# A change to a kernel

A Trainium2 kernel in raw Bass. Each change is traced through the code before it is run; then its result is given, and at the end why.

## The inputs

From the reference program:

~~~python
kernel_name = 'mk_gps_d2_gnn_r16_37ac4c'
~~~

The reference program's inputs, by name, type and shape:

~~~text
x: float32 [3125, 256]
src: int32 [103125]
dst: int32 [103125]
edge_type_8: int32 [103125]
L0_gnn_theta_w: float32 [256, 256]
L0_gnn_theta_b: float32 [256]
L0_gnn_phi_w: float32 [256, 256]
L0_gnn_phi_b: float32 [256]
L0_mix_W_qkv: float32 [256, 768]
L0_mix_b_qkv: float32 [768]
L0_mix_W_out: float32 [256, 256]
L0_mix_b_out: float32 [256]
L0_ffn_Wr: float32 [256, 8]
L0_ffn_br: float32 [8]
L0_ffn_W1: float32 [8, 256, 512]
L0_ffn_b1: float32 [8, 512]
L0_ffn_W2: float32 [8, 512, 256]
L0_ffn_b2: float32 [8, 256]
L0_ffn_gamma: float32 [256]
L0_ffn_beta: float32 [256]
L1_gnn_basis: float32 [4, 256, 256]
L1_gnn_comp: float32 [8, 4]
L1_gnn_loop_w: float32 [256, 256]
L1_gnn_h_bias: float32 [256]
L1_gnn_ln_gamma: float32 [256]
L1_gnn_ln_beta: float32 [256]
L1_mix_W_qkv: float32 [256, 384]
L1_mix_W_out: float32 [128, 256]
L1_mix_b_out: float32 [256]
L1_ffn_gamma: float32 [256]
L1_ffn_beta: float32 [256]
L1_ffn_Wr: float32 [256, 8]
L1_ffn_br: float32 [8]
L1_ffn_W1: float32 [8, 256, 512]
L1_ffn_b1: float32 [8, 512]
L1_ffn_W2: float32 [8, 512, 256]
L1_ffn_b2: float32 [8, 256]
~~~

## The kernel

This version passes the check below. Parts that the changes do not touch are left out, as marked.

~~~python
import concourse.bass as bass
from concourse import mybir
from contextlib import ExitStack
F32 = mybir.dt.float32
I32 = mybir.dt.int32
U32 = mybir.dt.uint32
ALU = mybir.AluOpType
ACT = mybir.ActivationFunctionType
AX = mybir.AxisListType.X
N, D = 3125, 256
NODE_P, NT = 125, 25
GRP = 5
NG = NT // GRP
# ... lines 14 to 29 left out
LN_EPS = 1e-5
assert NODE_P * NT == N and LANES * STEPS > EDGES and TAIL == RING // 2 and SLOT_BLOCKS % TURN == 0
class Own:
    def __init__(self, eng, sem):
        self.eng, self.sem, self.done = eng, sem, 0
    def step(self, ins):
        ins.then_inc(self.sem, 1)
        self.done = self.done + 1
    def settle(self):
        self.eng.wait_ge(self.sem, self.done)
    def link(self, ins):
        self.step(ins)
        self.settle()
    def loop(self, i, start, per):
        self.base, self.per = self.done, per
        self.done = (i - start) * per + self.base
    def left(self, turns):
        self.done = self.base + turns * self.per
def free(g, u, slots):
    before = slots if u >= slots else GRP - max(w for w in range(GRP) if w % slots == u) + u
    return g * GRP + u + 1 + GRP - before
class Names:
# ... lines 52 to 68 stand in the diff
    ident_zero, ident_done, consts = sem("ident_zero"), sem("ident_done"), sem("consts")
    stats_asks, stats_gives = sem("stats_asks"), sem("stats_gives")
    xs_ready, xs_free, xt_psum, xt_free, xt_copied = (sem(n) for n in ("xs_ready", "xs_free", "xt_psum", "xt_free", "xt_copied"))
    b_psum, b_free, b_stored = sem("b_psum"), sem("b_free"), sem("b_stored")
    wdiff, edge_diag, edge_rows, lanes_of = sem("wdiff"), sem("edge_diag"), sem("edge_rows"), sem("lanes_of")
    dstf_ready, dstf_stored, cnt_used = sem("dstf_ready"), sem("dstf_stored"), sem("cnt_used")
    P = NODE_P
    PS, A = K.PS, K.arena
# ... lines 77 to 83 left out
    with nc.Block() as block:
        @block.sync
        def _(sp):
            sp.dma_start(dsti, K.in_dst).then_inc(loaded_e, 16)
            for g in range(NG):
                tiles = slice(g * GRP, (g + 1) * GRP)
                sp.dma_start(K.X[:P, tiles, :], K.in_x.rearrange("(p t) d -> p t d", t=NT)[:, tiles, :]).then_inc(loaded_x[g], 16)
# ... lines 91 to 99 left out
        def _(pool):
# ... lines 101 to 108 left out
            nc.gpsimd.memset(K.eps[:], LN_EPS).then_inc(consts, 1)
# ... lines 110 to 118 left out
        def _(act):
            act.wait_ge(stats_asks, 1)
            nc.scalar.activation(K.std[:P], K.t3[:P], ACT.Sqrt).then_inc(stats_gives, 1)
            act.sem_inc(xt_free, GRP)
            act.sem_inc(b_free, GRP)
            with act.Fori(0, NG) as g:
                for u in range(GRP):
                    hold(act, K, xt_psum, g * GRP + u + 1)
                    nc.scalar.copy(K.xTs[:, u], K.pT(u)).then_inc(xt_copied, 1)
                    nc.scalar.copy(K.XT[:, :, bass.ds((g * GRP + u) * P, P)], K.pT(u)).then_inc(xt_free, 1)
# ... lines 129 to 132 left out
        def _(pe):
# ... lines 134 to 139 left out
            with pe.Fori(0, NG) as g:
                for u in range(GRP):
                    pe.wait_ge(xs_ready, g * GRP + u + 1)
                    pe.wait_ge(xt_free, free(g, u, 4))
                    for k in range(DK):
                        last = nc.tensor.transpose(K.pT(u)[:, k, :], K.xs[:P, u, k * 128:(k + 1) * 128], K.ident[:P, :P])
                    last.then_inc(xt_psum, 1)
# ... lines 147 to 153 left out
        def _(v):
            own = K.own_v = Own(v, K.dve_own)
            v.wait_ge(loaded_e, 16)
            own.link(nc.vector.tensor_copy(dstf[:], dsti))
            v.sem_inc(dstf_ready, 1)
# ... lines 159 to 170 left out
            nc.vector.tensor_tensor(K.wB[:], K.wphi[:], K.wtheta[:], ALU.subtract).then_inc(wdiff, 1)
            for g in range(NG):
                v.wait_ge(loaded_x[g], 16)
                for t in range(g * GRP, (g + 1) * GRP):
                    own.step(nc.vector.bn_stats(K.S[:P, t, :], K.X[:P, t, :]))
            own.settle()
            norm_stats(nc, K, v, own, stats_asks, stats_gives)
            with v.Fori(0, NG) as g:
                normalise(K, nc, v, g, xt_free, xs_ready)
# ... lines 180 to 204 left out
def end_rows(nc, K, own):
    t2, t3 = K.t2[:NODE_P], K.t3[:NODE_P]
    own.link(nc.vector.tensor_tensor(t3, K.cnt_lt[:NODE_P], K.cnt_le[:NODE_P], ALU.is_equal))
    own.link(nc.vector.tensor_scalar(t2, K.cnt_le[:NODE_P], -1.0, float(EMPTY + 1), ALU.mult, ALU.add))
    own.link(nc.vector.tensor_tensor(t2, t2, t3, ALU.mult))
    own.link(nc.vector.scalar_tensor_tensor(t2, K.cnt_le[:NODE_P], -1.0, t2, ALU.add, ALU.add))
    own.link(nc.vector.tensor_copy(K.end_i[:NODE_P], t2))
# ... lines 212 to 219 left out
def gather_rounds(eng, one):
    one(0, RING, True)
    with eng.Fori(1, ROUNDS) as i:
# ... lines 223 to 230 left out
def gather_sync(nc, K, sp, L):
    def one(i, steps, first):
# ... lines 233 to 239 left out
def gather_pool(nc, K, pool, L):
    def one(i, steps, first):
        for s in range(steps):
            if s % (RING // 2) == 0:
                hold(pool, K, L.index_staged[s // (RING // 2)], i * 16 + 16)
            if s % HB == 0 and not first:
                hold(pool, K, L.written[s // HB], i * 16)
                hold(pool, K, L.folded, (i - 1) * RING + s + HB + 1)
            if first and s == RING - 1:
# ... lines 249 to 253 left out
def gather_fold(nc, K, v, L, i, steps, first, beside=None):
    for s in range(steps):
        hold(v, K, K.landed[s], i * 16 + 16 + L.base[s])
        if not (first and s == 0):
# ... lines 258 to 263 left out
CARRY_SEMS = "trail_up scanned trail_back first_landed fixed neutral_set neutral_stored".split()
# ... lines 265 to 274 left out
def carry_vector(nc, K, v, own, L, c):
    own.link(nc.vector.memset(K.neutral[:], L.neutral))
    v.sem_inc(c.neutral_set, 1)
# ... lines 278 to 287 left out
def carry_pool(nc, K, pool, L, c):
# ... lines 289 to 294 left out
    pool.sem_inc(c.first_landed, 1)
# ... lines 296 to 309 left out
def gather0_mix0(nc, K, sem):
# ... lines 311 to 319 left out
    P, PS, A = NODE_P, K.PS, K.arena
    K2 = A[:P, 0:NT * D].rearrange("p (t d) -> p t d", d=D)
    K.dst_part = K2
# ... lines 323 to 331 left out
    K.KVW = KVW = piece(DK * D).rearrange("p (k n) -> p k n", k=DK)
    K.wE = wE = piece(DK * 512).rearrange("p (k n) -> p k n", k=DK)
    kvT = piece(DK * D).rearrange("p (k n) -> p k n", k=DK)
    K.trail = piece(DK * (1 + LANES)).rearrange("p (k n) -> p k n", k=DK)
    K.rowE = piece(512)[0:1, :]
# ... lines 337 to 345 left out
    with nc.Block() as block:
# ... lines 347 to 362 left out
        def _(act):
            act.sem_inc(qk_free, GRP)
            act.sem_inc(q2T_free, GRP)
            act.sem_inc(v_free, GRP)
            with act.Fori(0, NG) as g:
                for u in range(GRP):
                    nc.scalar.copy(K.xTs[:, u], K.XT[:, :, bass.ds((g * GRP + u) * P, P)]).then_inc(x_staged, 1)
# ... lines 370 to 385 left out
            nc.scalar.activation(K.std[:P], K.q4sum[:P], ACT.Sqrt).then_inc(roots, 1)
            act.wait_ge(r_ready, 1)
            with act.Fori(0, NG) as g:
                for u in range(GRP):
                    nc.scalar.copy(K.xTs[:, u], K.XT[:, :, bass.ds((g * GRP + u) * P, P)]).then_inc(x_staged, 1)
# ... lines 391 to 399 left out
            nc.scalar.activation(K.nrm[:, 2:4], K.nrm[:, 0:2], ACT.Sqrt).then_inc(norm_root, 1)
            act.wait_ge(acc_free, NT + GRP)
            act.sem_inc(ae_free, GRP)
            with act.Fori(0, NG) as g:
                for u in range(GRP):
# ... lines 405 to 408 left out
                    nc.scalar.copy(K.xTs[:, u], K.XT[:, :, cols]).then_inc(x_staged, 1)
                    nc.scalar.copy(K.ys[:, u, 0:DK * P].rearrange("p (k n) -> p k n", k=DK), K.Q2T[:, :, cols]).then_inc(q_staged, 1)
                for u in range(GRP):
                    t = g * GRP + u
                    hold(act, K, mix_added, t + 1)
                    nc.scalar.copy(tile_of(K.dst_part, t), PS[:P, u, 0:D]).then_inc(ae_free, 1)
        @block.tensor
        def _(pe):
            pe.wait_ge(centred, 1)
            with pe.Fori(0, NG) as g:
                for u in range(GRP):
                    t = g * GRP + u
                    pe.wait_ge(x_staged, t + 1)
# ... lines 422 to 433 left out
            pe.sem_inc(acc_free, GRP)
            for bank in (5, 6):
                nc.tensor.matmul(PS[:, bank, :], K.zeros[:, 0:128], wqk[:, 0, :], start=True, stop=False)
            with pe.Fori(0, NG) as g:
                for u in range(GRP):
                    t = g * GRP + u
                    pe.wait_ge(x_staged, t + 1 + NT)
# ... lines 441 to 468 left out
            with pe.Fori(0, NG) as g:
                for u in range(GRP):
                    t = g * GRP + u
                    pe.wait_ge(x_staged, t + 1 + 2 * NT)
# ... lines 473 to 486 left out
        def _(v):
            own = K.own_v
            own.eng = v
# ... lines 490 to 501 left out
            v.sem_inc(centred, 1)
# ... lines 503 to 506 left out
            nc.vector.reciprocal(K.kscale[:P], K.kscale[:P]).then_inc(r_ready, 1)
            own.link(nc.vector.tensor_scalar(K.q2sum[:P], K.q2sum[:P], 1e-7, None, ALU.add))
            own.link(nc.vector.reciprocal(K.q2sum[:P], K.q2sum[:P]))
            own.link(nc.vector.tensor_tensor(K.t1[:P], K.std[:P], K.q2sum[:P], ALU.mult))
            own.link(nc.vector.tensor_scalar(K.t1[:P], K.t1[:P], 1e-12, None, ALU.max))
            own.link(nc.vector.reciprocal(K.t1[:P], K.t1[:P]))
            own.link(nc.vector.scalar_tensor_tensor(K.qscale[:P], K.q2sum[:P], N ** -0.5, K.t1[:P], ALU.mult, ALU.mult))
# ... lines 514 to 520 left out
            own.link(nc.vector.reciprocal(K.nrm[:, 2:4], K.nrm[:, 2:4]))
# ... lines 522 to 528 left out
            v.sem_inc(end_weights, 1)
            v.sem_inc(p1_free, GRP)
            with v.Fori(0, NG) as g:
                def constant_part(s):
                    u, X = s // 3, K.X[:P]
                    if s % 3 == 0 and u < GRP:
                        t = g * GRP + u
                        v.wait_ge(ae_psum, t + 1)
                        nc.vector.tensor_tensor(tile_of(X, t), tile_of(X, t), PS[:P, u, D:2 * D], ALU.add).then_inc(mix_added, 1)
                def attention_part(s):
                    u, X = s // 3, K.X[:P]
                    if s % 3 == 0 and u < GRP:
# ... lines 541 to 543 left out
                        nc.vector.scalar_tensor_tensor(tile_of(X, t), PS[:P, 5 + u % 3, 0:D], col(K.qscale, t), tile_of(X, t),
# ... lines 545 to 553 left out
def gather_ends(nc, K, pool, m_used):
    for t in range(NT):
# ... lines 556 to 558 left out
        nc.gpsimd.indirect_dma_start(K.G[:NODE_P, u, :], None, K.hist,
                                     bass.IndirectOffsetOnAxis(ap=K.end_i[:NODE_P, t:t + 1], axis=0)
# ... lines 561 to 564 left out
def tile_of(buf, t):
    return buf[:, bass.ds(t, 1), :].rearrange("p a d -> p (a d)")
def col(buf, t):
    return buf[:NODE_P, bass.ds(t, 1)]
def ends0(nc, K, sem):
    m_used, summed = sem("e0_m_used"), sem("e0_summed")
    P, G, X = NODE_P, K.G, K.X[:NODE_P]
    base = list(K.landed_total)
    with nc.Block() as block:
# ... lines 574 to 577 left out
        def _(v):
            own = K.own_v
            own.eng = v
            with v.Fori(0, NG) as g:
                own.loop(g, 0, GRP)
                for u in range(GRP):
                    t = g * GRP + u
                    hold(v, K, K.landed[u], g * 16 + 16 + base[u])
                    nc.vector.tensor_tensor(K.xs[:P, u], G[:P, u, :], tile_of(K.dst_part, t), ALU.add).then_inc(m_used, 1)
                for u in range(GRP):
                    t = g * GRP + u
                    hold(v, K, m_used, t + 1)
                    nc.vector.scalar_tensor_tensor(tile_of(X, t), K.xs[:P, u], 0.0, tile_of(X, t), ALU.max, ALU.add).then_inc(summed, 1)
                for u in range(GRP):
                    t = g * GRP + u
                    hold(v, K, summed, t + 1)
                    own.step(nc.vector.bn_stats(K.S[:P, bass.ds(t, 1), :], tile_of(X, t)))
            own.left(NG)
            own.settle()
    ends_taken(K)
def transposes(K, nc, pe, g, ready, xt_psum, xt_free, ring):
    for u in range(GRP):
        pe.wait_ge(ready, g * GRP + u + 1)
        pe.wait_ge(xt_free, free(g, u, ring))
        for k in range(DK):
            last = nc.tensor.transpose(K.PS[:, u % ring, k * NODE_P:(k + 1) * NODE_P], K.xs[:NODE_P, u, k * 128:(k + 1) * 128],
                                       K.ident[:NODE_P, :NODE_P])
        last.then_inc(xt_psum, 1)
def normalise(K, nc, v, g, xt_free, xs_ready):
    for u in range(GRP):
        t = g * GRP + u
        hold(v, K, xt_free, t + 1)
        nc.vector.tensor_scalar(K.xs[:NODE_P, u], tile_of(K.X[:NODE_P], t), col(K.rstd, t), col(K.nmr, t),
                                ALU.mult, ALU.add).then_inc(xs_ready, 1)
def add_normed_scalar(nc, K, act, a, stats_ready, normed):
    act.wait_ge(stats_ready, 1)
    with act.Fori(0, NG) as g:
        for u in range(GRP):
            t = g * GRP + u
            nc.scalar.activation(tile_of(a, t), tile_of(a, t), ACT.Identity, scale=col(K.rstd, t), bias=col(K.nmr, t)).then_inc(normed, 1)
def add_normed_vector(nc, K, v, own, a, gamma, normed):
    P, X = NODE_P, K.X[:NODE_P]
    gamma_group = gamma[:P].unsqueeze(1).broadcast_to([P, GRP, D])
    with v.Fori(0, NG) as g:
        own.loop(g, 0, 2 + GRP)
        tiles = bass.ds(g * GRP, GRP)
        hold(v, K, normed, g * GRP + GRP)
        own.step(nc.vector.tensor_tensor(a[:, tiles, :], a[:, tiles, :], gamma_group, ALU.mult))
        hold(v, K, own.sem, own.done)
        own.step(nc.vector.tensor_tensor(X[:, tiles, :], X[:, tiles, :], a[:, tiles, :], ALU.add))
        hold(v, K, own.sem, own.done)
        for u in range(GRP):
            own.step(nc.vector.bn_stats(K.S[:P, bass.ds(g * GRP + u, 1), :], tile_of(X, g * GRP + u)))
    own.left(NG)
# ... lines 632 to 640 stand in the diff
        nonlocal at
        at += n
        return A[:, at - n:at]
    a = piece(NT * D)[:P].rearrange("p (t d) -> p t d", d=D)
    W1 = [piece(DK * F).rearrange("p (k f) -> p k f", k=DK) for _ in range(2)]
    W2 = [piece(FK * D).rearrange("p (f d) -> p f d", f=FK) for _ in range(2)]
    b1 = [piece(FK) for _ in range(2)]
    b2 = [piece(D)[:P] for _ in range(2)]
    HR = 5
    hs = [piece(FK * P).rearrange("p (f n) -> p f n", f=FK) for _ in range(HR)]
    gb = piece(2 * D)
# ... lines 652 to 663 left out
    K.relW = A[:, ARENA - DK * E8 * D:ARENA].rearrange("p (k n) -> p k n", k=DK)
# ... lines 665 to 668 left out
    K.srcf = srcf = Gf[:, 4 * DK * D:4 * DK * D + IC]
# ... lines 670 to 674 left out
    loads = [(gb, ins["gamma_beta0"].broadcast_to([128, 2 * D])), (wr, ins["ffn0_Wr"].rearrange("(k p) e -> p k e", p=128)),
# ... lines 676 to 678 left out
    with nc.Block() as block:
        @block.sync
        def _(sp):
            for dst, src in loads:
                sp.dma_start(dst, src).then_inc(loaded, 16)
            for dst, src in loads_next:
                sp.dma_start(dst, src).then_inc(loaded_next, 16)
# ... lines 686 to 697 left out
        def _(act):
            act.wait_ge(asks, 1)
            nc.scalar.activation(K.std[:P], K.t3[:P], ACT.Sqrt).then_inc(gives, 1)
            act.sem_inc(xt_free, GRP)
            with act.Fori(0, NG) as g:
                for u in range(GRP):
                    t = g * GRP + u
                    hold(act, K, xt_psum, t + 1)
                    for k in range(DK):
                        last = nc.scalar.activation(XT[:, k, bass.ds(t * P, P)], PS[:, u % 4, k * P:(k + 1) * P], ACT.Copy,
                                                    accum_out=means[:, k, bass.ds(t, 1)])
                    last.then_inc(xt_free, 1)
            for n in range(3):
                act.wait_ge(exp_asks, n + 1)
# ... lines 712 to 718 stand in the diff
                        act.wait_ge(h_psum, g * (2 * GRP) + j + 1)
                        act.wait_ge(y_free, g * GRP + u + GRP - 1)
                        for f in range(FK):
# ... lines 722 to 730 stand in the diff
            with pe.Fori(0, NG) as g:
                transposes(K, nc, pe, g, xs_ready, xt_psum, xt_free, 4)
            pe.wait_ge(loaded_next, 16 * len(loads_next))
            nc.tensor.matmul(PS[:, 5, 0:32], K.ones[0:1, :], comp_row, start=True, stop=True).then_inc(comp_psum, 1)
            pe.wait_ge(mean_ready, 1)
            for k in range(DK):
                nc.tensor.matmul(PS[:, 6, 0:E8], spread[:, k, :], wr[:, k, :], start=k == 0, stop=False)
            nc.tensor.matmul(PS[:, 6, 0:E8], K.ones[0:1, :], br, start=False, stop=True).then_inc(logits_psum, 1)
            pe.wait_ge(weights_ready, 1)
            def hidden(g, u):
                for e in range(2):
                    j = 2 * u + e
                    pe.wait_ge(h_ready, g * (2 * GRP) + j + 1)
# ... lines 744 to 747 left out
                    last.then_inc(h_psum, 1)
            def output(g, u):
                pe.wait_ge(h_ready, g * (2 * GRP) + 2 * u + 2 + HR)
                pe.wait_ge(y_free, free(g, u, 3))
# ... lines 752 to 755 left out
                last.then_inc(y_psum, 1)
            pe.sem_inc(h_ready, HR)
# ... lines 758 to 764 left out
        def _(v):
            own = K.own_v
            own.eng = v
            link = own.link
            norm_stats(nc, K, v, own, asks, gives)
            link(nc.vector.tensor_copy(partf, K.parti[:]))
            with v.Fori(0, NG) as g:
                normalise(K, nc, v, g, xt_free, xs_ready)
            v.wait_ge(xt_free, NT + GRP)
# ... lines 774 to 777 left out
            v.wait_ge(comp_psum, 1)
            link(nc.vector.tensor_copy(comp, PS[:, 5, 0:32]))
            v.sem_inc(mean_ready, 1)
            v.wait_ge(logits_psum, 1)
            def softmax(n, src):
                link(nc.vector.tensor_reduce(m1, src, AX, ALU.max))
                link(nc.vector.tensor_scalar(lg, src, m1, None, ALU.subtract))
                v.sem_inc(exp_asks, 1)
                v.wait_ge(exp_gives, n)
                link(nc.vector.tensor_reduce(m1, ex, AX, ALU.add))
                link(nc.vector.reciprocal(m1, m1))
# ... lines 789 to 791 left out
            link(nc.vector.reciprocal(top, top))
# ... lines 793 to 801 left out
            v.sem_inc(index_ready, 1)
            link(nc.vector.tensor_tensor(m2, top[:, 1:2], top[:, 0:1], ALU.subtract))
            v.sem_inc(exp_asks, 1)
            v.wait_ge(exp_gives, 3)
            link(nc.vector.tensor_scalar(m1, m3, 1.0, None, ALU.add))
            link(nc.vector.reciprocal(wts[:, 0:1], m1))
# ... lines 808 to 814 left out
            v.sem_inc(weights_ready, 1)
            v.sem_inc(y_free, GRP)
            for b in range(4):
                for r in range(E8):
                    w, f = K.relW[:, :, r * D:(r + 1) * D], comp[:, r * 4 + b:r * 4 + b + 1]
                    if b == 0:
                        own.step(nc.vector.tensor_scalar(w, basis[:, b], f, None, ALU.mult))
                    else:
                        own.step(nc.vector.scalar_tensor_tensor(w, basis[:, b], f, w, ALU.mult, ALU.add))
                own.settle()
            v.wait_ge(loaded_next, 16 * len(loads_next))
            link(nc.vector.tensor_copy(srcf, srcf.bitcast(I32)))
            link(nc.vector.tensor_copy(typf, typf.bitcast(I32)))
# ... lines 828 to 836 stand in the diff
                    own.step(nc.vector.tensor_scalar(tile_of(a, t), tile_of(K.X[:P], t), col(K.rstd, t), col(K.nmr, t), ALU.mult, ALU.add))
# ... lines 838 to 843 stand in the diff
                    hold(v, K, y_psum, t + 1)
                    nc.vector.tensor_tensor(tile_of(a, t), tile_of(a, t), PS[:P, 5 + u % 3, 0:D], ALU.add).then_inc(y_free, 1)
                for u in range(GRP):
# ... lines 847 to 862 stand in the diff
    P, PS, A, XT = NODE_P, K.PS, K.arena, K.XT
    RW = E8 * D
    W = K.relW
    H = A[:P, 0:GRP * RW].rearrange("p (s n) -> p s n", s=GRP)
    assert GRP * RW <= ARENA - DK * RW
    def groups(eng, group):
        group(0, True, False)
        with eng.Fori(1, NG - 1) as g:
            group(g, False, False)
        group(NG - 1, False, True)
    with nc.Block() as block:
        @block.sync
        def _(sp):
            sp.dma_start(K.slots.rearrange("(j p) d -> p j d", p=BLOCK), K.zeros[:].unsqueeze(1).broadcast_to([BLOCK, SLOT_BLOCKS, D])
                         ).then_inc(K.slots_zeroed, 16)
            sp.dma_start(K.index1, K.srcf.bitcast(I32)).then_inc(index_stored, 16)
            with sp.Fori(0, NG) as g:
                for u in range(GRP):
                    t = g * GRP + u
                    sp.wait_ge(act_full, t + 1)
                    sp.wait_ge(dve_free, 1 + t)
                    sp.dma_start(K.htab.rearrange("(p t r) d -> p t (r d)", t=NT, r=E8)[:, bass.ds(t, 1), :].rearrange("p a n -> p (a n)"),
                                 H[:, u, :]).then_inc(stored[u], 16)
            for u in range(GRP):
                sp.wait_ge(stored[u], 16 * NG)
# ... lines 888 to 895 stand in the diff
                nc.scalar.copy(K.xTs[:, u], pt).then_inc(x_staged, 1)
                nc.scalar.copy(XT[:, :, bass.ds(t * P, P)], pt).then_inc(xt_free, 1)
            def group(g, first, last):
                for u in range(GRP):
                    t = g * GRP + u
                    if not first:
                        act.wait_ge(stored[u], g * 16)
                    for c in range(2):
                        act.wait_ge(chunk_psum[c], t + 1)
                        copied = nc.scalar.copy(H[:, u, c * 512:(c + 1) * 512], PS[:P, 2 + c, :])
                        copied.then_inc(act_free if c == 0 else act_full, 1)
                    if not last:
                        act.wait_ge(chunk_psum[3], t + 1)
                        staged(t + GRP, u)
            for u in range(GRP):
                staged(u, u)
            groups(act, group)
        @block.tensor
        def _(pe):
            def transposed(t, u, start):
                pe.wait_ge(xs_ready, t + 1)
                if not start:
                    pe.wait_ge(xt_free, t if u == 0 else t - 1)
                for k in range(DK):
                    last_k = nc.tensor.transpose(PS[:, u % 2, k * P:(k + 1) * P], K.xs[:P, u, k * 128:(k + 1) * 128], K.ident[:P, :P])
                last_k.then_inc(xt_psum, 1)
            def group(g, first, last):
                for u in range(GRP):
                    t = g * GRP + u
                    pe.wait_ge(x_staged, t + 1)
                    for c in range(4):
                        if not (first and u == 0):
                            pe.wait_ge((act_free, act_full, staged_free, dve_free)[c], t)
                        for k in range(DK):
                            last_k = nc.tensor.matmul(PS[:P, 2 + c, :], K.xTs[:, u, k, :], W[:, k, c * 512:(c + 1) * 512], start=k == 0, stop=k == DK - 1)
                        last_k.then_inc(chunk_psum[c], 1)
                    if not last:
                        transposed(t + GRP, u, False)
            for u in range(GRP):
                transposed(u, u, u < 2)
# ... lines 936 to 944 stand in the diff
                for u in range(GRP):
                    t = g * GRP + u
                    if not last:
                        hold(v, K, xt_psum, t + 1)
                        normalised(t + GRP, u)
                    if not first:
                        v.wait_ge(stored[u], g * 16)
                    for c in (2, 3):
                        v.wait_ge(chunk_psum[c], t + 1)
                        nc.vector.tensor_copy(H[:, u, c * 512:(c + 1) * 512], PS[:P, 2 + c, :]).then_inc(staged_free if c == 2 else dve_free, 1)
            for u in range(GRP):
                normalised(u, u)
            groups(v, group)
def gather1_mix1(nc, K, sem):
    L = K.pass1 = Pass(K, sem, "sum", K.htab, K.index1, K.keep, ALU.mult, ALU.add, K.lane_keep, 0.0)
    names = """loaded x_staged kq_psum kq_free v_psum v_free kq_done max_ready exp_ready kT_psum kT_free acc_free ctx_done
               ctx_ready ctxT_psum ctxT_ready w_psum end_weights q_staged ae_psum ae_free mix_added""".split()
    (loaded, x_staged, kq_psum, kq_free, v_psum, v_free, kq_done, max_ready, exp_ready, kT_psum, kT_free, acc_free, ctx_done,
# ... lines 963 to 965 left out
    P, PS, A, XT = NODE_P, K.PS, K.arena, K.XT
# ... lines 967 to 978 left out
    K.trail = piece(DK * (1 + LANES)).rearrange("p (k n) -> p k n", k=DK)
    kmax, ksum, kfac = piece(1), piece(NT), piece(1)
    K.own_part = piece(NT * D)[:P].rearrange("p (t d) -> p t d", d=D)
# ... lines 982 to 986 left out
    with nc.Block() as block:
# ... lines 988 to 999 left out
        def _(act):
            act.sem_inc(kq_free, GRP)
            act.sem_inc(v_free, GRP)
            act.sem_inc(kT_free, GRP)
            with act.Fori(0, NG) as g:
                for u in range(GRP):
                    nc.scalar.copy(K.xTs[:, u], XT[:, :, bass.ds((g * GRP + u) * P, P)]).then_inc(x_staged, 1)
                for u in range(GRP):
# ... lines 1008 to 1011 left out
                    nc.scalar.copy(tile_of(V, t), PS[:P, 5 + u % 3, 0:128]).then_inc(v_free, 1)
# ... lines 1013 to 1024 left out
            act.sem_inc(ae_free, GRP)
            with act.Fori(0, NG) as g:
                for u in range(GRP):
                    t = g * GRP + u
                    hold(act, K, ae_free, t + 1)
                    nc.scalar.copy(K.xTs[:, u], XT[:, :, bass.ds(t * P, P)]).then_inc(x_staged, 1)
                    nc.scalar.copy(K.ys[:, u, 128:128 + P], KQ[:, 0, bass.ds(t * P, P)]).then_inc(q_staged, 1)
                for u in range(GRP):
                    t = g * GRP + u
                    hold(act, K, mix_added, t + 1)
                    nc.scalar.copy(tile_of(K.own_part, t), PS[:P, u, 0:D]).then_inc(ae_free, 1)
        @block.tensor
        def _(pe):
            pe.wait_ge(loaded, 16 * len(loads))
            with pe.Fori(0, NG) as g:
                for u in range(GRP):
                    t = g * GRP + u
                    pe.wait_ge(x_staged, t + 1)
# ... lines 1043 to 1053 left out
            pe.sem_inc(acc_free, GRP)
            nc.tensor.matmul(PS[:, 4, 0:128], K.zeros[:, 0:128], K.ones[:], start=True, stop=False)
            with pe.Fori(0, NG) as g:
# ... lines 1057 to 1061 left out
                for u in range(GRP):
                    t = g * GRP + u
                    pe.wait_ge(kT_free, t + 1 + GRP)
                    nc.tensor.matmul(PS[:, 4, 0:128], K.xs[:P, u, 0:128], tile_of(V, t), start=False, stop=False).then_inc(acc_free, 1)
# ... lines 1066 to 1071 left out
            with pe.Fori(0, NG) as g:
                for u in range(GRP):
# ... lines 1074 to 1076 left out
                    pe.wait_ge(x_staged, t + 1 + NT)
# ... lines 1078 to 1084 left out
        def _(v):
            own = K.own_v
            own.eng = v
# ... lines 1088 to 1104 left out
            link(nc.vector.reciprocal(kfac, kfac))
# ... lines 1106 to 1114 left out
            v.sem_inc(end_weights, 1)
            with v.Fori(0, NG) as g:
                def mix_part(s):
                    u, X = s // 3, K.X[:P]
                    if s % 3 == 0 and u < GRP:
                        t = g * GRP + u
                        v.wait_ge(ae_psum, t + 1)
                        nc.vector.tensor_tensor(tile_of(X, t), tile_of(X, t), PS[:P, u, D:2 * D], ALU.add).then_inc(mix_added, 1)
# ... lines 1123 to 1129 left out
def ends1(nc, K, sem):
    names = "loaded m_used gelu_done asks gives stats_ready normed".split()
    loaded, m_used, gelu_done, asks, gives, stats_ready, normed = (sem("e1_" + n) for n in names)
    P, G, a = NODE_P, K.G, K.own_part
    base = list(K.landed_total)
    gamma = K.wphi[:, 0, :]
    with nc.Block() as block:
# ... lines 1137 to 1143 left out
        def _(act):
            with act.Fori(0, NG) as g:
                for u in range(GRP):
                    t = g * GRP + u
                    hold(act, K, m_used, t + 1)
                    nc.scalar.activation(tile_of(a, t), K.xs[:P, u], ACT.Gelu).then_inc(gelu_done, 1)
            act.wait_ge(asks, 1)
            nc.scalar.activation(K.std[:P], K.t3[:P], ACT.Sqrt).then_inc(gives, 1)
            add_normed_scalar(nc, K, act, a, stats_ready, normed)
        @block.vector
        def _(v):
            own = K.own_v
            own.eng = v
            v.wait_ge(loaded, 16)
            v.sem_inc(gelu_done, GRP)
            with v.Fori(0, NG) as g:
                own.loop(g, 0, GRP)
                for u in range(GRP):
# ... lines 1162 to 1164 left out
                    nc.vector.tensor_tensor(K.xs[:P, u], G[:P, u, :], tile_of(a, t), ALU.add).then_inc(m_used, 1)
                for u in range(GRP):
                    t = g * GRP + u
                    hold(v, K, gelu_done, t + 1 + GRP)
                    own.step(nc.vector.bn_stats(K.S[:P, bass.ds(t, 1), :], tile_of(a, t)))
            own.left(NG)
            own.settle()
            norm_stats(nc, K, v, own, asks, gives)
            v.sem_inc(stats_ready, 1)
            add_normed_vector(nc, K, v, own, a, gamma, normed)
    ends_taken(K)
def experts1(nc, K, sem):
# ... lines 1177 to 1184 left out
    P, PS = NODE_P, K.PS
# ... lines 1186 to 1207 left out
    before, rowi = piece(128), piece(128).bitcast(I32)
# ... lines 1209 to 1218 left out
    G = K.G[:].rearrange("p s d -> p (s d)")
# ... lines 1220 to 1242 left out
    def turns(eng, one, peeled=1):
# ... lines 1244 to 1248 left out
    with nc.Block() as block:
        @block.sync
        def _(sp):
# ... lines 1252 to 1256 left out
            with sp.Fori(0, TURNS) as i:
                for u in range(TURN):
                    sp.wait_ge(xt_psum, NT + GRP - TURN + i * TURN + u + 1)
                    sp.dma_start(K.xs[:, u, :], block_of(K.slots, i * TURN + u)).then_inc(rows_in[u], 16)
            for g in range(NG):
                sp.wait_ge(out_ready, GRP * (g + 1))
                sp.dma_start(K.out3[:, g * GRP:(g + 1) * GRP, :], K.X[:P, g * GRP:(g + 1) * GRP, :]).then_inc(out_stored, 16)
# ... lines 1264 to 1289 left out
        def _(act):
            act.wait_ge(asks, 1)
            nc.scalar.activation(K.std[:P], K.t3[:P], ACT.Sqrt).then_inc(gives, 1)
            act.sem_inc(xt_free, GRP)
            def front(g, rows):
                for u in range(GRP):
                    t = g * GRP + u
                    act.wait_ge(lg_psum, t + 1)
                    act.wait_ge(xt_psum, t + 1 + GRP)
                    nc.scalar.copy(K.xTs[:, u].rearrange("p k n -> p (k n)"), PS[:, u % 4, 0:DK * P]).then_inc(xt_free, 1)
# ... lines 1300 to 1305 left out
            def transposed(j, u):
                act.wait_ge(xt_psum, NT + GRP + j + 1)
                nc.scalar.copy(xT[u % TURN], PS[:, u % 2, 0:D]).then_inc(rowT_ready, 1)
            def one(i, first, last):
                for u in range(TURN):
# ... lines 1311 to 1315 left out
                    act.wait_ge(h_psum, j + 1)
                    if not (first and u < 2):
                        act.wait_ge(y_psum, j - 1)
# ... lines 1319 to 1321 left out
                    last_f.then_inc(h_ready, 1)
            turns(act, one)
        @block.tensor
        def _(pe):
            pe.wait_ge(loaded, 16 * len(loads))
            nc.tensor.matmul(PS[:, 7, 0:E8], K.ones[0:1, :], br, start=True, stop=True).then_inc(br_psum, 1)
            pe.sem_inc(xt_psum, GRP)
            pe.sem_inc(lg_psum, GRP)
            def front(g, rows):
                pe.wait_ge(xs_ready, g + 1)
                for u in range(GRP):
                    pe.wait_ge(xt_free, free(g, u, 4))
                    for k in range(DK):
                        last_k = nc.tensor.transpose(PS[:, u % 4, k * P:(k + 1) * P], rows[:P, u, k * 128:(k + 1) * 128], K.ident[:P, :P])
                    last_k.then_inc(xt_psum, 1)
                for u in range(GRP):
                    t = g * GRP + u
                    pe.wait_ge(xt_free, t + 1 + GRP)
# ... lines 1340 to 1349 left out
            def transposed(i, u):
# ... lines 1351 to 1356 left out
                last_k.then_inc(xt_psum, 1)
            def output(j, u):
                e = pe.value_load(expert_i[0:1, bass.ds(j, 1)], min_val=0, max_val=E8 - 1)
                pe.wait_ge(h_ready, j + 1)
# ... lines 1361 to 1365 left out
                last_f.then_inc(y_psum, 1)
            def one(i, first, last):
                if first:
                    transposed(0, 0)
                for u in range(TURN):
# ... lines 1371 to 1375 left out
                    if not (first and u < 2):
                        pe.wait_ge(h_ready, j - 1)
# ... lines 1378 to 1381 left out
                    last_k.then_inc(h_psum, 1)
# ... lines 1383 to 1387 left out
        def _(v):
# ... lines 1389 to 1400 left out
            v.sem_inc(lg_free, GRP)
            def logits(g):
                for u in range(GRP):
                    hold(v, K, lg_psum, g * GRP + u + 1 + GRP)
                    nc.vector.tensor_tensor(tile_of(lgs, g * GRP + u), PS[:P, 4 + u % 3, 0:E8], brB, ALU.add).then_inc(lg_free, 1)
            def rows(g, buf, first):
                if not first:
                    v.wait_ge(xt_psum, g * GRP)
# ... lines 1409 to 1414 left out
                nc.vector.tensor_tensor(buf[:P], buf[:P], spread_group(gamma_beta[:, D:2 * D]), ALU.add).then_inc(xs_ready, 1)
# ... lines 1416 to 1440 left out
            v.sem_inc(exp_asks, 1)
# ... lines 1442 to 1507 left out
            with v.Fori(0, NG) as g:
                for k, (weight, done) in enumerate(((m1, first_added), (m2, out_ready))):
                    for u in range(GRP):
                        t, s = g * GRP + u, 2 * u + k
                        X = tile_of(K.X[:P], t)
# ... lines 1513 to 1515 left out
                        nc.vector.scalar_tensor_tensor(X, ys_node[:, s, :], weight[:, bass.ds(t, 1)], X, ALU.mult, ALU.add).then_inc(done, 1)
def program(nc, out, ins):
    K = Names()
# ... lines 1519 to 1522 left out
        def sem(name):
            return nc.alloc_semaphore(name)
        def dram(name, shape, dt=F32):
            return nc.dram_tensor(name, shape, dt).ap()
        K.ins = ins
        K.in_x, K.in_dst = ins["x"], ins["dst"]
        K.X = sb("X", [128, NT, D])
        K.XTraw = sb("XT", [128, NT * D])
        K.XT = K.XTraw[:, 0:DK * N].rearrange("p (k n) -> p k n", k=DK)
        K.G = sb("G", [128, RING, D])
        K.keep = sb("keep", [128, STEPS])
        K.pen = sb("pen", [128, STEPS])
        K.arena = sb("arena", [128, ARENA])
        K.xs = sb("xs", [128, GRP, D])
        K.xTs = sb("xTs", [128, GRP, DK, NODE_P])
        K.S = sb("S", [128, NT, 6])
        K.t1, K.t2, K.t3, K.std, K.rstd, K.nmr = (sb(n, [128, NT]) for n in ("t1", "t2", "t3", "std", "rstd", "nmr"))
        K.node, K.lane, K.inlane, K.cnt_le, K.cnt_lt = (sb(n, [128, NT]) for n in ("node", "lane", "inlane", "cnt_le", "cnt_lt"))
        K.q2sum, K.k2sum, K.q4sum, K.kscale, K.qscale = (sb(n, [128, NT]) for n in ("q2sum", "k2sum", "q4sum", "kscale", "qscale"))
        K.nrm, K.junk, K.neutral = sb("nrm", [128, 8]), sb("junk", [128, D]), sb("neutral", [1, D])
        K.zeros, K.ys = sb("zeros", [128, D]), sb("ys", [128, GRP, D])
        K.ranki = sb("ranki", [128, NT, E8], I32)
        K.slots, K.slot_ys = dram("slots", [SLOT_BLOCKS * BLOCK, D]), dram("slot_ys", [SLOT_BLOCKS * BLOCK, D])
        K.slots_zeroed = sem("slots_zeroed")
        K.htab = dram("htab", [N * E8, D])
        K.index1 = dram("index1", [LANES, STEPS + RING - TAIL], I32)
        K.out3 = out.rearrange("(p t) d -> p t d", t=NT)
        K.index_sb = sb("index_sb", [128, RING], I32)
        K.nodei, K.lane_i, K.end_i = (sb(n, [128, NT], I32) for n in ("nodei", "lane_i", "end_i"))
        K.goes_on, K.first_i = sb("goes_on", [128, 4]), sb("first_i", [128, 1], I32)
        K.parti = sb("parti", [128, 1], I32)
        K.zero, K.eps = sb("zero", [128, 1]), sb("eps", [128, 1])
        K.ones, K.ident = sb("ones", [128, 128]), sb("ident", [128, 128])
        K.edge_rows = sb("edge_rows_sb", [128, 2, LANES])
        K.lane_keep, K.lane_pen = sb("lane_keep", [128, LANES]), sb("lane_pen", [128, LANES])
        K.wB, K.wphi, K.wtheta = (sb(n, [128, DK, D]) for n in ("wB", "wphi", "wtheta"))
        K.PS = ctx.enter_context(nc.psum_tensor("PS", [128, 8, 512], F32))
        K.pT = lambda u: K.PS[:, u % 4, 0:DK * NODE_P].rearrange("p (k n) -> p k n", k=DK)
        K.pB = lambda u: K.PS[:NODE_P, 4 + u % 3, 0:D]
        K.landed = [sem(f"landed{s}") for s in range(RING)]
        K.landed_total = [16 * GRP if s < GRP else 0 for s in range(RING)]
        K.dve_own, K.waits_passed = sem("dve_own"), sem("waits_passed")
        K.dstf_dram = dram("dstf_dram", [LANES, STEPS])
        K.cnt_dram = dram("cnt_dram", [N + 1])
        K.btab2 = dram("btab", [N, D])
        K.btab = K.btab2.rearrange("(p t) d -> p t d", t=NT)
        wk = lambda name: ins[name].rearrange("(k p) n -> p k n", p=128)
        K.early_loads = [(K.wphi[:], wk("phi_wT")), (K.wtheta[:], wk("theta_wT"))]
        K.hist = dram("hist", [LANES * STEPS + 1, D])
        K.hist3 = K.hist[0:LANES * STEPS, :].rearrange("(p k) d -> p k d", k=STEPS)
        K.in_src = ins["src"]
# ... lines 1574 to 1622 left out
~~~

## The check

Each version is built for the chip and then run in the instruction-level simulator with its race detector on. The run must end, and the outputs must be finite and agree with the reference within bounds. A version can fail by a data race, a semaphore race, a deadlock, NaN or inf, wrong values, a read of memory that it has not written, or a refusal by the build. The simulator fills memory that was never written with NaN and refuses most reads of bytes that still belong to an earlier tile.

## Change 1, to the kernel above

~~~diff
--- before.py
+++ after.py
@@ -52,17 +52,23 @@
     pass
 def hold(eng, K, sem, value):
     eng.wait_ge(sem, value).then_inc(K.waits_passed, 1)
+def variances(nc, K, own, tiles, n, act_asks):
+    S, P = K.S[:NODE_P, tiles, :], NODE_P
+    t1, t2, t3 = K.t1[:P, 0:n], K.t2[:P, 0:n], K.t3[:P, 0:n]
+    own.link(nc.vector.tensor_tensor(t1, S[:, :, 1], S[:, :, 4], ALU.add))
+    own.link(nc.vector.tensor_tensor(t2, S[:, :, 1], S[:, :, 4], ALU.subtract))
+    own.link(nc.vector.tensor_tensor(t3, S[:, :, 2], S[:, :, 5], ALU.add))
+    own.link(nc.vector.tensor_tensor(t2, t2, t2, ALU.mult))
+    own.link(nc.vector.tensor_scalar(t2, t2, 0.25, LN_EPS, ALU.mult, ALU.add))
+    nc.vector.scalar_tensor_tensor(t3, t3, 1.0 / D, t2, ALU.mult, ALU.add).then_inc(act_asks, 1)
+def scales(nc, K, v, own, tiles, n, act_gives, given):
+    P = NODE_P
+    hold(v, K, act_gives, given)
+    own.link(nc.vector.reciprocal(K.rstd[:P, tiles], K.std[:P, 0:n]))
+    own.link(nc.vector.scalar_tensor_tensor(K.nmr[:P, tiles], K.t1[:P, 0:n], -0.5, K.rstd[:P, tiles], ALU.mult, ALU.mult))
 def norm_stats(nc, K, v, own, act_asks, act_gives):
-    S, P = K.S, NODE_P
-    own.link(nc.vector.tensor_tensor(K.t1[:P], S[:P, :, 1], S[:P, :, 4], ALU.add))
-    own.link(nc.vector.tensor_tensor(K.t2[:P], S[:P, :, 1], S[:P, :, 4], ALU.subtract))
-    own.link(nc.vector.tensor_tensor(K.t3[:P], S[:P, :, 2], S[:P, :, 5], ALU.add))
-    own.link(nc.vector.tensor_tensor(K.t2[:P], K.t2[:P], K.t2[:P], ALU.mult))
-    own.link(nc.vector.tensor_scalar(K.t2[:P], K.t2[:P], 0.25, LN_EPS, ALU.mult, ALU.add))
-    nc.vector.scalar_tensor_tensor(K.t3[:P], K.t3[:P], 1.0 / D, K.t2[:P], ALU.mult, ALU.add).then_inc(act_asks, 1)
-    v.wait_ge(act_gives, 1)
-    own.link(nc.vector.reciprocal(K.rstd[:P], K.std[:P]))
-    own.link(nc.vector.scalar_tensor_tensor(K.nmr[:P], K.t1[:P], -0.5, K.rstd[:P], ALU.mult, ALU.mult))
+    variances(nc, K, own, slice(0, NT), NT, act_asks)
+    scales(nc, K, v, own, slice(0, NT), NT, act_gives, 1)
 def setup(nc, K, sem):
     loaded_x = [sem(f"loaded_x{g}") for g in range(NG)]
     loaded_w, loaded_e = sem("loaded_w"), sem("loaded_e")
@@ -632,9 +638,9 @@
     own.settle()
 def experts0(nc, K, sem):
     names = """loaded asks gives xs_ready xt_psum xt_free mean_ready logits_psum exp_asks exp_gives index_ready weights_ready
-               h_psum h_ready y_psum y_free asks2 gives2 stats_ready normed loaded_next comp_psum""".split()
+               h_psum h_ready y_psum y_free asks_a gives_a asks_x gives_x loaded_next comp_psum""".split()
     (loaded, asks, gives, xs_ready, xt_psum, xt_free, mean_ready, logits_psum, exp_asks, exp_gives, index_ready, weights_ready,
-     h_psum, h_ready, y_psum, y_free, asks2, gives2, stats_ready, normed, loaded_next, comp_psum) = (sem("f0_" + n) for n in names)
+     h_psum, h_ready, y_psum, y_free, asks_a, gives_a, asks_x, gives_x, loaded_next, comp_psum) = (sem("f0_" + n) for n in names)
     P, PS, A, XT = NODE_P, K.PS, K.arena, K.XT
     at = 0
     def piece(n):
@@ -712,7 +718,10 @@
                 src, dst = ((lg, ex), (lg, ex), (m2, m3))[n]
                 nc.scalar.activation(dst, src, ACT.Exp).then_inc(exp_gives, 1)
             act.wait_ge(weights_ready, 1)
-            with act.Fori(0, NG) as g:
+            def root(asks_, gives_, g):
+                act.wait_ge(asks_, g + 1)
+                nc.scalar.activation(K.std[:P, 0:GRP], K.t3[:P, 0:GRP], ACT.Sqrt).then_inc(gives_, 1)
+            def group(g, first):
                 for u in range(GRP):
                     for e in range(2):
                         j = 2 * u + e
@@ -722,9 +731,15 @@
                             last = nc.scalar.activation(hs[j % HR][:, f, :], PS[:, j % HR, f * P:(f + 1) * P], ACT.Gelu,
                                                         bias=b1[e][:, f:f + 1])
                         last.then_inc(h_ready, 1)
-            act.wait_ge(asks2, 1)
-            nc.scalar.activation(K.std[:P], K.t3[:P], ACT.Sqrt).then_inc(gives2, 1)
-            add_normed_scalar(nc, K, act, a, stats_ready, normed)
+                    if u == 0 and not first:
+                        root(asks_a, gives_a, g - 1)
+                    if u == 2 and not first:
+                        root(asks_x, gives_x, g - 1)
+            group(0, True)
+            with act.Fori(1, NG) as g:
+                group(g, False)
+            root(asks_a, gives_a, NG - 1)
+            root(asks_x, gives_x, NG - 1)
         @block.tensor
         def _(pe):
             pe.wait_ge(loaded, 16 * len(loads))
@@ -828,9 +843,7 @@
             link(nc.vector.scalar_tensor_tensor(srcf, srcf, float(E8), typf, ALU.mult, ALU.add))
             link(nc.vector.tensor_copy(srcf.bitcast(I32), srcf))
             group_rows = lambda r: r.unsqueeze(1).broadcast_to([P, GRP, D])
-            with v.Fori(0, NG) as g:
-                own.loop(g, 0, 2 * GRP + 2)
-                mark = [0] * GRP
+            def experts_sum(g):
                 tiles = bass.ds(g * GRP, GRP)
                 for u in range(GRP):
                     t = g * GRP + u
@@ -838,6 +851,8 @@
                 hold(v, K, own.sem, own.done)
                 own.step(nc.vector.tensor_tensor(a[:, tiles, :], a[:, tiles, :], group_rows(b2[0]), ALU.add))
                 own.step(nc.vector.tensor_tensor(K.X[:P, tiles, :], K.X[:P, tiles, :], group_rows(gb[:P, D:2 * D]), ALU.add))
+                if g is not first_group:
+                    normed_sum(g - 1)
                 for u in range(GRP):
                     t = g * GRP + u
                     hold(v, K, own.sem, own.done)
@@ -847,16 +862,40 @@
                     t = g * GRP + u
                     hold(v, K, y_free, t + 1 + GRP)
                     own.step(nc.vector.bn_stats(K.S[:P, bass.ds(t, 1), :], tile_of(a, t)))
-            own.left(NG)
-            own.settle()
-            norm_stats(nc, K, v, own, asks2, gives2)
-            v.sem_inc(stats_ready, 1)
-            add_normed_vector(nc, K, v, own, a, gb[:, 0:D], normed)
+                own.settle()
+                variances(nc, K, own, tiles, GRP, asks_a)
+            def normed_sum(g):
+                tiles = bass.ds(g * GRP, GRP)
+                scales(nc, K, v, own, tiles, GRP, gives_a, g + 1)
+                for u in range(GRP):
+                    t = g * GRP + u
+                    own.step(nc.vector.tensor_scalar(tile_of(a, t), tile_of(a, t), col(K.rstd, t), col(K.nmr, t), ALU.mult, ALU.add))
+                hold(v, K, own.sem, own.done)
+                own.step(nc.vector.tensor_tensor(a[:, tiles, :], a[:, tiles, :], group_rows(gb[:P, 0:D]), ALU.mult))
+                hold(v, K, own.sem, own.done)
+                own.step(nc.vector.tensor_tensor(K.X[:P, tiles, :], K.X[:P, tiles, :], a[:, tiles, :], ALU.add))
+                hold(v, K, own.sem, own.done)
+                for u in range(GRP):
+                    t = g * GRP + u
+                    own.step(nc.vector.bn_stats(K.S[:P, bass.ds(t, 1), :], tile_of(K.X[:P], t)))
+                own.settle()
+                variances(nc, K, own, tiles, GRP, asks_x)
+                scales(nc, K, v, own, tiles, GRP, gives_x, g + 1)
+            first_group = 0
+            at_first = own.done
+            experts_sum(first_group)
+            per_sum = own.done - at_first
+            per_normed = 2 + GRP + 2 + GRP + 5 + 2
+            with v.Fori(1, NG) as g:
+                own.loop(g, 1, per_sum + per_normed)
+                experts_sum(g)
+            own.left(NG - 1)
+            normed_sum(NG - 1)
     for s in range(8):
         K.landed_total[s] += 16
 def relations(nc, K, sem):
-    names = "asks gives xs_ready xt_psum xt_free x_staged act_free dve_free act_full index_stored staged_free".split()
-    (asks, gives, xs_ready, xt_psum, xt_free, x_staged, act_free, dve_free, act_full, index_stored, staged_free) = (
+    names = "xs_ready xt_psum xt_free x_staged act_free dve_free act_full index_stored staged_free".split()
+    (xs_ready, xt_psum, xt_free, x_staged, act_free, dve_free, act_full, index_stored, staged_free) = (
         sem("r_" + n) for n in names)
     chunk_psum = [sem(f"r_chunk_psum{c}") for c in range(4)]
     stored = [sem(f"r_stored{u}") for u in range(GRP)]
@@ -888,8 +927,6 @@
             sp.wait_ge(index_stored, 16)
         @block.scalar
         def _(act):
-            act.wait_ge(asks, 1)
-            nc.scalar.activation(K.std[:P], K.t3[:P], ACT.Sqrt).then_inc(gives, 1)
             def staged(t, u):
                 hold(act, K, xt_psum, t + 1)
                 pt = PS[:, u % 2, 0:DK * P].rearrange("p (k n) -> p k n", k=DK)
@@ -936,9 +973,6 @@
             groups(pe, group)
         @block.vector
         def _(v):
-            own = K.own_v
-            own.eng = v
-            norm_stats(nc, K, v, own, asks, gives)
             def normalised(t, u):
                 nc.vector.tensor_scalar(K.xs[:P, u], tile_of(K.X[:P], t), col(K.rstd, t), col(K.nmr, t), ALU.mult, ALU.add).then_inc(xs_ready, 1)
             def group(g, first, last):
~~~

### Trace

1. The diff, in order.
 - `norm_stats` is split into `variances` (t1, t2, t3 columns 0:n, S tiles, increments `act_asks`) and `scales` (waits `act_gives` with `hold`, writes rstd and nmr tiles).
 - In `experts0` the semaphores asks2, gives2, stats_ready and normed become asks_a, gives_a, asks_x and gives_x.
 - The ACT loop is peeled: `group(0, True)`, then Fori(1, NG) with `root` calls after u = 0 and u = 2, and two roots at the end. The final Sqrt and `add_normed_scalar` go.
 - The vector loop becomes `experts_sum(g)`, with `normed_sum(g - 1)` in the middle. It touches a, X, S, rstd, nmr, t1 to t3 and std. Group 0 is peeled and `normed_sum(NG - 1)` ends it.
 - `relations` loses its Sqrt, asks/gives, and its `norm_stats`.

2. `norm_stats` for its other callers: `slice(0, NT)` with n = 25 gives the same operands as before, and t1[:, 0:25] is the whole buffer. The wait becomes `hold(v, K, act_gives, 1)`, the same value plus an increment of waits_passed. The five links and the sixth instruction with `act_asks` are unchanged. This closes.

3. Does the count of `own` agree with the loop? `experts_sum(0)` steps 5 tensor_scalar, 2 additions, 5 bn_stats and 5 links in `variances`, so per_sum is 17. The y additions increment y_free rather than `own`, and the former count 2 * GRP + 2 = 12 agrees with 5 + 2 + 5. `normed_sum` steps 2 + 5 + 2 + 5 + 5 + 2 = 21, as `per_normed` says. The loop advances 38 a trip, and `own.left(NG - 1)` gives base + 152 after four trips. `g is not first_group` is false for the integer 0 and true for a loop value. The counts hold.

4. Is scratch overwritten too early? `variances(asks_a)` for group g-1 leaves t1[0:5] until `scales(gives_a)` in the next trip. What the diff and printed lines show between them is the tensor_scalar of a and the two additions, which do not touch t1. `variances(asks_x)` rewrites t1 to t3 only after gives_a has been waited for and both links of `scales` have settled. ACT overwrites std for x after asks_x, which follows the settled reciprocal.

 The first norm's rstd and nmr columns for group g are read by the tensor_scalar of group g, while `normed_sum(g - 1)` writes only columns of group g-1. No early overwrite appears.

5. Do the requests and answers match in number? After `experts_sum(0)`, asks_a is 1. At g = 1, `root(asks_a, gives_a, g - 1)` waits for asks_a >= 1 and raises gives_a to 1; `normed_sum(0)` waits for gives_a >= 1. For x, the wait is again asks_x >= 1, then gives_x >= 1. The final roots wait for 5 of each, and `normed_sum(4)` waits for 5. The numbers match, so what remains is where each wait stands in its engine's order.

6. Vector order in trip g = 1: five tensor_scalar, two additions, `normed_sum(0)`, and only then the loop with
 `hold(v, K, y_psum, t + 1)` and the addition `.then_inc(y_free, 1)`. Inside `normed_sum(0)` the last call is `scales(nc, K, v, own, tiles, GRP, gives_x, g + 1)`, a hold on gives_x >= 1. So no y addition of group 1 is issued until gives_x reaches 1.

7. What is y_free at that point? `v.sem_inc(y_free, GRP)` gives 5, and the five additions of group 0 give 5 more: 10. The bn_stats wait `t + 1 + GRP` (10 at t = 4) confirms one increment per tile. The printed additions of group 1 are the next increments of y_free, and the existing waits count no others.

8. ACT order in trip g = 1. Each tile's two activations groups wait first with
 `act.wait_ge(h_psum, g * (2 * GRP) + j + 1)` and
 `act.wait_ge(y_free, g * GRP + u + GRP - 1)`.
 - u = 0: 5 + 0 + 4 = 9, met by 10. Then `root(asks_a, gives_a, 0)` raises gives_a to 1, so the vector passes its first hold.
 - u = 1: 5 + 1 + 4 = 10, met.
 - u = 2: 5 + 2 + 4 = 11, not met by 10. The eleventh increment is the y addition of tile 5, u = 0 of group 1.
 
 `root(asks_x, gives_x, g - 1)` stands under `if u == 2 and not first`, after the `for e` loop of u = 2, so it is behind that wait.

9. Can anything else break the circle? ACT's 11 on y_free agrees with hs having HR = 5 slots: tile t asks that tile t - 2 has been summed. In group 0 this is harmless, because `experts_sum(0)` calls no `normed_sum`. From g = 1 on, the vector holds gives_x >= 1 before its y addition for tile 5, and ACT holds y_free >= 11 before it can give gives_x. gives_x has no other increment before that root: the last roots come after the Fori. The tensor engine raises h_psum and y_psum, neither of which supplies either count. The Trainium skill's overview says engines run parallel streams that synchronize only through semaphores, and its PSUM page says the ScalarE and VectorE queues are strict FIFO, so neither engine passes its own wait. The circle is closed.

10. The remaining place: `relations` now takes rstd and nmr as they stand at the end of `experts0`. `normed_sum` for every group ends with `scales(gives_x)` and its settled links, so all 25 columns would be written from X's statistics before the block ends. The removed `own.eng = v` there goes with the `own` use it served. No separate fault is found.

11. Weighing: counts, scratch and semaphore totals close, but steps 6 to 9 show a cycle that does not depend on timing: in trip 1 the vector engine waits for gives_x and ACT waits for y_free = 11. It is met in the first trip of the new loop. The forecast is a deadlock.

Verdict before the run: it deadlocks (chance of passing: 2 in 100).

### Result

The version deadlocked.

~~~text
DeadlockException: Deadlock detected!
simulate(): machine quiescent with 9 timeline(s) still parked — deadlock:
  Core 0: DVE waits for ACT, ACT waits for DVE.
  The program has branches, so an instruction said to be still to come may never run.
  Core 0: DVE is stuck at I-4214 (EventSemaphore, just before kernel.py:67): f0_gives_x (Sem138) is 0 and must be >= 1. ACT I-3293 (Activation, kernel.py:723) would add 1, but comes 11 instructions after I-3280, where ACT is stuck; 1 more instruction would add to it.
  Core 0: ACT is stuck at I-3280 (Activation, kernel.py:731): f0_y_free (Sem134) is 10 and must be >= 11. DVE I-4225 (TensorTensor, kernel.py:860) would add 1, but comes 7 instructions after I-4214, where DVE is stuck; 4 more instructions would add to it.
  Core 0: PE is stuck at I-3568 (EventSemaphore, just before kernel.py:769): f0_h_ready (Sem132) is 19 and must be >= 21. ACT I-3245 (Activation, kernel.py:731) adds 1 on each pass of its loop, and ACT is stuck in that loop at I-3280; 9 more instructions would add to it.
  Core 0: SP is stuck at I-4389 (EventSemaphore, just after kernel.py:691): barrier_Pool_Activation_PE_DVE_SP_release (Sem97) is 0 and must be >= 1. PL I-4392 (EventSem
~~~

## Trying a fix

Steps 6 to 9 found this circle. The message shows `f0_gives_x` at 0 of 1 for DVE and `f0_y_free` at 10 of 11 for ACT, exactly step 8's count for u = 2. The x root must stand before that wait, yet after the root for a.

~~~diff
--- before.py
+++ after.py
@@ -734,5 +734,5 @@
                     if u == 0 and not first:
                         root(asks_a, gives_a, g - 1)
-                    if u == 2 and not first:
+                    if u == 1 and not first:
                         root(asks_x, gives_x, g - 1)
             group(0, True)
~~~

After u = 1 in trip g, ACT has needed `y_free` of only 5g + 5, which the earlier groups supply. DVE reaches `asks_x` after `gives_a` without another wait on ACT or PE, so both roots are answered before ACT asks for 5g + 6. The totals of requests, answers and `own` stay as they were. The risk is a race or a wrong value in the first full passage of `normed_sum`; the recounted scratch waits make that small. Chance of passing: 88 in 100.

The patched version passed the check.

The run confirms the patch: the build, the race checks and the values hold through all groups, though the patched version was not run on a chip. It cures the circle. One tile of ACT work, not two, now stands between the two roots. That PE hands over the y products of the group before, which `asks_a` needs, rests on its loop in the left-out lines 758 to 764; the failing run, in which DVE had passed its hold on `gives_a`, shows it for the first trip, and the patched run for the others. "The x root must stand before that wait" is too strong: calling `normed_sum(g - 1)` after the group's first y addition, untested, would raise `y_free` to 11 and so meet that wait. After all five y additions it would close another circle, since those of u = 3 and 4 need ACT work that stands behind the x root.

## Why change 1 failed

The rule: an answer that one engine holds for may not stand, in the giver's order, behind a wait for something the holder does later. It follows from the in-order streams that step 9 cites. Before the change the same `y_free` wait was harmless, because the y additions waited for no ACT root inside the loop.

A chip would hang too: the waits are in the program, and the Trainium skill's page on debugging hangs lists unsatisfiable semaphore waits as a cause.

The trace in hindsight. Steps 6 to 9 decided it, and they hold. Step 4's scratch ordering rested on the vector loop, which the diff and the printed lines show in full, and the failing run stopped before it tested the later groups. The patched version keeps the same counts and the same scratch handling, so its run does test them.

To carry over. When one engine's loop gains a wait for an answer from another engine, list every wait ahead of that answer in the other engine's order, and check that none needs an increment which now stands behind the new wait. A wait that guards buffer reuse should be tested for whether it waits on the buffer's reader or on something later.
